# A change to a kernel

A Trainium2 kernel in Tile for eight cores. Each change is traced through the code before it is run; then its result is given, and at the end why.

## The inputs

From the reference program:

~~~python
kernel_name = 'mk_sandwich_d1_jaxref_r4_8dcafb'
~~~

The reference program's inputs, by name, type and shape, before any split over the cores:

~~~text
L0_attn_x: bfloat16 [2, 2048, 256]
L0_attn_norm_w: bfloat16 [256]
L0_attn_in_proj_w: bfloat16 [1024, 256]
L0_attn_conv_w: bfloat16 [512, 4]
L0_attn_conv_b: bfloat16 [512]
L0_attn_x_proj_w: bfloat16 [48, 512]
L0_attn_dt_proj_w: bfloat16 [512, 16]
L0_attn_dt_proj_b: bfloat16 [512]
L0_attn_A_log: bfloat16 [512, 16]
L0_attn_D: bfloat16 [512]
L0_attn_out_proj_w: bfloat16 [256, 512]
L0_ffn_w1_w: bfloat16 [1024, 256]
L0_ffn_w1_s: bfloat16 [1024]
L0_ffn_w2_w: bfloat16 [1024, 256]
L0_ffn_w2_s: bfloat16 [1024]
L0_ffn_h1_w: bfloat16 [1024, 1024]
L0_ffn_h1_s: bfloat16 [1024]
L0_ffn_h2_w: bfloat16 [1024, 1024]
L0_ffn_h2_s: bfloat16 [1024]
L0_ffn_w3_w: bfloat16 [256, 1024]
L0_ffn_w3_s: bfloat16 [256]
~~~

## The kernel

This version passes the check below. Lines that stand in the diff are not repeated here, as marked.

~~~python
import numpy as np
from concourse import mybir
import concourse.bass as bass
F = mybir.dt.float32
B = mybir.dt.bfloat16
AF = mybir.ActivationFunctionType
OP = mybir.AluOpType
G = [list(range(8))]
ALL = ("core_a", "core_b", "hbm")
NCH = 4
W = 64
CT = 8 * W
def input_shard_spec():
    return {
        "L0_attn_A_log": (("core_b", "hbm"), None),
        "L0_ffn_w1_w": (ALL, None),
        "L0_ffn_w1_s": (ALL,),
        "L0_ffn_w2_w": (ALL, None),
        "L0_ffn_w2_s": (ALL,),
        "L0_ffn_h1_w": (ALL, None),
        "L0_ffn_h1_s": (ALL,),
        "L0_ffn_h2_w": (ALL, None),
        "L0_ffn_h2_s": (ALL,),
        "L0_ffn_w3_w": (None, ALL),
    }
def kernel(tc, ins, outs):
    nc = tc.nc
    ins = {k: v[tuple(slice(None) for _ in v.shape)] for k, v in ins.items()}
    x = ins["L0_attn_x"]
    out = outs[0]
    pid = nc.partition_id()
    bat = pid // 4
    prev = (pid + 7) % 8
    bc_dram = [nc.dram_tensor("bc_dram0", [32, 2, 8, W], B), nc.dram_tensor("bc_dram1", [32, 6, 8, W], B)]
    from contextlib import ExitStack
    with ExitStack() as st:
        cst = st.enter_context(tc.sbuf_pool(name="cst", bufs=1))
        psY = st.enter_context(tc.psum_pool(name="psY", bufs=2))
        psF = st.enter_context(tc.psum_pool(name="psF", bufs=2))
        psS = st.enter_context(tc.psum_pool(name="psS", bufs=1))
        psB = st.enter_context(tc.psum_pool(name="psB", bufs=1))
        sc = st.enter_context(tc.sbuf_pool(name="sc", bufs=3))
        st.enter_context(tc.manual_schedule())
        ff = st.enter_context(tc.sbuf_pool(name="ff", bufs=2))
        pre_cm = tc.sbuf_pool(name="pre", bufs=1)
        pre = pre_cm.__enter__()
        def ps1():
            return psB.tile([128, 512], F, name="sb")
        def ps1p():
            return psS.tile([128, 512], F, name="s1")
        def ps2():
            return psF.tile([128, 2, 512], F, name="f2")
        ident = cst.tile([128, 128], B, name="ident")
        nc.gpsimd.memset(ident[:], 1.0)
        nc.gpsimd.affine_select(out=ident[:], in_=ident[:], compare_op=OP.is_equal, fill=0.0, base=0,
# ... lines 56 to 61 stand in the diff
        xh = pre.tile([6, 256], B, name="xh")
        xh2 = pre.tile([18, 256], B, name="xh2")
        wn = pre.tile([128, 8, 256], B, name="wn")
        cw = pre.tile([128, 4, 4], B, name="cw")
        def load_x(eng, b, c0, c1):
            xb = x[b].rearrange("(c r i) e -> i c r e", c=NCH, r=8)
            eng.dma_start(out=xt[b * W:(b + 1) * W, c0:c1, :].unsqueeze(2), in_=xb[:, c0:c1, bass.ds(pid, 1), :])
        def load_halo(eng, b, c):
            off = prev * W + (W - 3) if c == 0 else pid * W + (c * CT - 3)
# ... lines 71 to 82 stand in the diff
        mdr = nc.inline_tensor(mtab, name="mtab")
        nc.scalar.dma_start(out=msk[:], in_=mdr[bass.ds(pid, 1), :, :].rearrange("a p o -> (a p) o"))
        rows = pre.tile([6, 128], B, name="rows")
        nc.scalar.dma_start(out=rows[4:6, :], in_=ins["L0_attn_norm_w"].rearrange("(o p) -> o p", p=128))
        nc.scalar.dma_start(out=rows[0:4, :], in_=ins["L0_attn_D"].rearrange("(o p) -> o p", p=128))
        cb_row = pre.tile([1, 512], B, name="cb_row")
        nc.scalar.dma_start(out=cb_row[:], in_=ins["L0_attn_conv_b"].unsqueeze(0))
        xpn = pre.tile([48, 512], B, name="xpn")
        nc.sync.dma_start(out=xpn[:], in_=ins["L0_attn_x_proj_w"])
        dwn = pre.tile([128, 4, 16], B, name="dwn")
        nc.sync.dma_start(out=dwn[:], in_=ins["L0_attn_dt_proj_w"].rearrange("(o p) r -> p o r", p=128))
        db_row = pre.tile([1, 512], B, name="db_row")
        nc.sync.dma_start(out=db_row[:], in_=ins["L0_attn_dt_proj_b"].unsqueeze(0))
        al = pre.tile([128, 16], B, name="al")
        nc.sync.dma_start(out=al[:], in_=ins["L0_attn_A_log"])
        for b in range(2):
            load_x(nc.sync, b, 1, 4)
        for c in range(1, NCH):
            for b in range(2):
                load_halo(nc.sync, b, c)
        nc.sync.dma_start(out=wn[:, 4:8, :], in_=ins["L0_attn_in_proj_w"][512:1024, :].rearrange("(o p) i -> p o i", p=128))
        opn = pre.tile([128, 2, 512], B, name="opn")
        nc.sync.dma_start(out=opn[:], in_=ins["L0_attn_out_proj_w"].rearrange("(o p) d -> p o d", p=128))
        fs = pre.tile([6, 128], B, name="fs")
        for k, nm in enumerate(("w1_s", "w2_s", "h1_s", "h2_s")):
            nc.sync.dma_start(out=fs[k:k + 1, :], in_=ins["L0_ffn_" + nm].unsqueeze(0))
        nc.sync.dma_start(out=fs[4:6, :], in_=ins["L0_ffn_w3_s"].rearrange("(o p) -> o p", p=128))
        fw = pre.tile([128, 2, 256], B, name="fw")
        nc.sync.dma_start(out=fw[:, 0, :], in_=ins["L0_ffn_w1_w"])
        nc.sync.dma_start(out=fw[:, 1, :], in_=ins["L0_ffn_w2_w"])
        fh = pre.tile([128, 2, 1024], B, name="fh")
        nc.sync.dma_start(out=fh[:, 0, :], in_=ins["L0_ffn_h1_w"])
        nc.sync.dma_start(out=fh[:, 1, :], in_=ins["L0_ffn_h2_w"])
        f3 = pre.tile([128, 2, 128], B, name="f3")
        nc.sync.dma_start(out=f3[:], in_=ins["L0_ffn_w3_w"].rearrange("(o p) i -> p o i", p=128))
        A = cst.tile([128, 16], F, name="A")
        EPS1 = 1e-5
# ... lines 120 to 147 stand in the diff
        r1 = cst.tile([128, 5], F, name="r1")
        xn = cst.tile([128, NCH, 256], B, name="xn")
        def stats(src, np_, col):
            s6 = ff.tile([128, 6], F, name="s6")
            nc.vector.bn_stats(out=s6[:np_, :], in_=src)
            nc.vector.bn_aggr(out=mv[:np_, col, :], in_=s6[:np_, :])
        rr = pre.tile([128, 5], F, name="rr")
        rt = pre.tile([128, 5], F, name="rt")
        def rms_rstd(c0, c1):
            nc.vector.tensor_scalar(out=rt[:, c0:c1], in0=mv[:, c0:c1, 1], scalar1=1.0 + EPS2, scalar2=EPS1 * EPS2,
                                    op0=OP.mult, op1=OP.add)
            nc.gpsimd.tensor_tensor(out=rr[:, c0:c1], in0=rt[:, c0:c1], in1=mhalf[:, c0:c1], op=OP.pow)
        def normed(src, np_, col):
            h = ff.tile([128, 256], B, name="hb")
            nc.vector.tensor_scalar(out=h[:np_, :], in0=src, scalar1=mv[:np_, col, 0:1], scalar2=rr[:np_, col:col + 1],
                                    op0=OP.subtract, op1=OP.mult)
            return h
        def tok_T(c, h):
            p = ps1()
# ... lines 167 to 172 stand in the diff
        def halo_T(h, np_, c0, c1):
            p = ps1()
            pb = p[:].bitcast(B)
# ... lines 176 to 203 stand in the diff
                for o in range(2):
                    nc.tensor.matmul(p[:, o, :], lhsT=wn[:, q * 2 + o, kk * 128:(kk + 1) * 128],
                                     rhs=dg[:, q * 2 + o, :, :].rearrange("p a b -> p (a b)"), start=True, stop=True)
                if kk == 0:
                    nc.scalar.activation(out=wu[:, kk, q * 2:q * 2 + 2, :], in_=p[:], func=AF.Copy,
                                         scale=cols[:, 4 + kk:5 + kk])
                else:
# ... lines 211 to 218 stand in the diff
        for o in range(4):
            nc.tensor.transpose(pb[:, o * 48:(o + 1) * 48], xpn[:, o * 128:(o + 1) * 128], ident[0:48, 0:48])
        nc.scalar.copy(out=xpT[:].rearrange("p a b -> p (a b)"), in_=pb[:, 0:192])
        dwT = pre.tile([16, 4, 128], B, name="dwT")
        p = ps1()
        pb = p[:].bitcast(B)
        for o in range(4):
            nc.tensor.transpose(pb[0:16, o * 128:(o + 1) * 128], dwn[:, o, :], ident[:])
        nc.scalar.copy(out=dwT[:].rearrange("p a b -> p (a b)"), in_=pb[0:16, 0:512])
        uc = cst.tile([128, 4, NCH, 128], B, name="uc")
        sz = cst.tile([128, 4, NCH, 128], B, name="sz")
        def hview(kk, c0, c1, t):
            return hT[:, kk, c0:c1, :, t:t + W].rearrange("p c b t -> p (c b) t")
        def conv_mm(dst, o, c0, c1):
            n = 0
            for kk in range(2):
                for t in range(4):
                    nc.tensor.matmul(dst, lhsT=wu[:, kk, o, t * 128:(t + 1) * 128], rhs=hview(kk, c0, c1, t),
                                     start=(n == 0), stop=False)
                    n += 1
            w = (c1 - c0) * 128
            nc.tensor.matmul(dst, lhsT=cb_row[:, o * 128:(o + 1) * 128], rhs=ones[:, :w], start=False, stop=True)
        def dt_mm(dst, o, xdt, w):
            nc.tensor.matmul(dst, lhsT=dwT[:, o, :], rhs=xdt[:, :w], start=True, stop=False)
            nc.tensor.matmul(dst, lhsT=db_row[:, o * 128:(o + 1) * 128], rhs=ones[:, :w], start=False, stop=True)
        rA = [cst.tile([128, 8, 2, 1, W], B, name="rA0"), cst.tile([128, 8, 2, 3, W], B, name="rA1")]
        sA = [pre.tile([128, 8, 2, 1, W], B, name="sA0"), pre.tile([128, 8, 2, 3, W], B, name="sA1")]
        xbc = [cst.tile([32, 128], B, name="xbc0"), cst.tile([32, 384], B, name="xbc1")]
# ... lines 247 to 272 stand in the diff
            for o in range(4):
                nc.tensor.matmul(pd[0:16, :w], lhsT=xpT[:, o, 0:16],
                                 rhs=uc[:, o, c0:c1, :].rearrange("p c n -> p (c n)"), start=(o == 0), stop=(o == 3))
# ... lines 276 to 287 stand in the diff
                    nc.scalar.activation(out=ov, in_=v[:, o - o0, :].rearrange("p (c b i) -> p c b i", b=2, i=W),
                                         func=AF.Softplus)
# ... lines 290 to 296 stand in the diff
        opT = cst.tile([128, 4, 256], B, name="opT")
        ucd = cst.tile([128, 4, NCH, 128], B, name="ucd")
        def z_part():
            for kk in range(2):
                p = ps1()
# ... lines 302 to 319 stand in the diff
            for d in range(4):
# ... lines 321 to 337 stand in the diff
        wA = []
        def ffn_weights():
            fsc = cst.tile([128, 6], F, name="fsc")
# ... lines 341 to 347 stand in the diff
                nc.vector.tensor_scalar(out=fd[:, k, :], in0=ident[:], scalar1=fsc[:, k:k + 1], scalar2=None,
                                        op0=OP.mult)
            srcs = [(fw[:, 0, 0:128], 0), (fw[:, 0, 128:256], 0), (fw[:, 1, 0:128], 1), (fw[:, 1, 128:256], 1)]
            srcs += [(fh[:, 0, k * 128:(k + 1) * 128], 2) for k in range(8)]
            srcs += [(fh[:, 1, k * 128:(k + 1) * 128], 3) for k in range(8)]
            srcs += [(f3[:, 0, :], 4), (f3[:, 1, :], 5)]
            for g in range(0, 22, 4):
                p = ps1()
                m = min(4, 22 - g)
# ... lines 357 to 363 stand in the diff
            late = st.enter_context(tc.sbuf_pool(name="late", bufs=1))
            for i, (lo, hi) in enumerate(((0, 4), (4, 12), (12, 20), (20, 22))):
                t = late.tile([128, 8, hi - lo, 128], B, name="wA%d" % i)
# ... lines 367 to 374 stand in the diff
        yps = [None] * NCH
        NG = NCH * 4
        bbt, cbt, dbt, hst = {}, {}, {}, {}
        dat, hct = {}, {}
        def loc(c):
            return (0, 0) if c == 0 else (1, c - 1)
        def load_bc(s):
            if s >= NG:
                return
            c, g = divmod(s, 4)
            part, k = loc(c)
            for d, q, nm in ((bbt, 0, "bb"), (cbt, 1, "cb")):
                t = sc.tile([128, 4, CT], B, name=nm)
                src = bc_dram[part][q * 16 + g * 4:q * 16 + g * 4 + 4, bass.ds(bat + 2 * k, 1), :, :]
                nc.sync.dma_start(out=t[:], in_=src.rearrange("n s r i -> n (s r i)").unsqueeze(0)
                                  .to_broadcast([128, 4, CT]))
                d[s] = t
        def rview(c, q):
            part, k = loc(c)
            return rA[part][:, :, q, k, :]
        def emit_exp(q):
# ... lines 396 to 402 stand in the diff
            return s % 5 == 2
        def emit_db(s, k):
            if s >= NG:
                return
            c, g = divmod(s, 4)
            if k == 0:
                dbt[s] = sc.tile([128, 4, 8, W], B, name="db", bufs=2)
            bv = bbt[s][:].rearrange("p n (r i) -> p n r i", r=8)
            if on_pool(s):
                nc.gpsimd.tensor_tensor(out=dbt[s][:, k, :, :], in0=bv[:, k, :, :], in1=rview(c, 1), op=OP.mult)
            elif k == 1:
                nc.vector.tensor_tensor(out=dbt[s][:], in0=bv,
                                        in1=rview(c, 1).unsqueeze(1).to_broadcast([128, 4, 8, W]), op=OP.mult)
        def emit_scan(q):
            s, k = divmod(q, 4)
            c, g = divmod(s, 4)
            n = g * 4 + k
            if k == 0:
                hst[s] = sc.tile([128, 4, CT], B, name="hs", bufs=2)
            nc.vector.tensor_tensor_scan(
                out=hst[s][:, k, :], data0=dat.pop(q)[:].rearrange("p r i -> p (r i)"),
                data1=dbt[s][:, k, :, :].rearrange("p r i -> p (r i)"),
                initial=state[:, n:n + 1], op0=OP.mult, op1=OP.add)
        def emit_hc(q):
            s, k = divmod(q, 4)
            c, g = divmod(s, 4)
            t = sc.tile([128, CT], B, name="hc", bufs=6)
            nc.gpsimd.tensor_tensor(out=t[:], in0=hst[s][:, k, :], in1=cbt[s][:, k, :], op=OP.mult)
            hct[q] = t
            if k == 3 and c < NCH - 1:
                nc.gpsimd.tensor_copy(out=state[:, g * 4:g * 4 + 4], in_=hst[s][:, :, CT - 1])
        def emit_ysum(q):
            if q < 0:
                return
            c, n = divmod(q, 16)
            if n == 0:
# ... lines 439 to 445 stand in the diff
            nc.vector.bn_stats(out=s6[:], in_=src)
            nc.vector.bn_aggr(out=m[:], in_=s6[:])
            e = ff.tile([128, 1], F, name="e1")
# ... lines 449 to 467 stand in the diff
                                    in1=sz[:, :, c, :].rearrange("p o (b i) -> p b o i", b=2), op=OP.mult)
            po = ps1p()
            nc.tensor.matmul(po[:, :256], lhsT=ident[:], rhs=xn[:, c, :], start=True, stop=False)
            for o in range(4):
                nc.tensor.matmul(po[:, :256], lhsT=ucd[:, o, c, :], rhs=opT[:, o, :], start=False, stop=False)
# ... lines 473 to 484 stand in the diff
            nc.vector.tensor_scalar(out=hb[:], in0=x1[:], scalar1=m[:, 0:1], scalar2=r[:], op0=OP.subtract, op1=OP.mult)
            pt_ = ps1p()
# ... lines 487 to 540 stand in the diff
                    out=out[b, c * CT:(c + 1) * CT, :].rearrange("(r i) e -> i r e", r=8),
                    in_=og[b * W:(b + 1) * W, :, :])
# ... lines 543 to 557 stand in the diff
            ready["pre"] = True
            yield from z_part()
# ... lines 560 to 596 stand in the diff
~~~

## The check

Each version is built for the chip and then run in the instruction-level simulator with its race detector on. The run must end, and the outputs must be finite and agree with the reference within bounds. A version can fail by a data race, a semaphore race, a deadlock, NaN or inf, wrong values, a read of memory that it has not written, or a refusal by the build. The simulator fills memory that was never written with NaN and refuses most reads of bytes that still belong to an earlier tile. Tile gives a tile its slot at its first write; tiles of one tag take their slots in the order in which the code first writes them, while other ready work may be reordered; a deadlock over slots is found when the kernel is built.

## Change 1, to the kernel above

~~~diff
--- before.py
+++ after.py
@@ -56,6 +56,8 @@
                                 pattern=[[-1, 128]], channel_multiplier=1)
         mhalf = cst.tile([128, 8], F, name="mhalf")
         nc.gpsimd.memset(mhalf[:], -0.5)
+        wsrc = pre.tile([128, 512], B, name="wsrc")
+        nc.vector.memset(wsrc[:], 0.0)
         ones = cst.tile([1, 512], B, name="ones")
         nc.vector.memset(ones[:], 1.0)
         xt = cst.tile([128, NCH, 256], B, name="xt")
@@ -71,12 +73,17 @@
             s = c * 2 + b if c == 0 else c * 2 + b - 2
             t = xh if c == 0 else xh2
             eng.dma_start(out=t[3 * s:3 * s + 3, :], in_=x[b, bass.ds(off, 3), :])
+        nc.gpsimd.dma_start(out=cw[:], in_=ins["L0_attn_conv_w"].rearrange("(o p) k -> p o k", p=128))
         load_x(nc.sync, 0, 0, 1)
         load_x(nc.scalar, 1, 0, 1)
-        nc.scalar.dma_start(out=cw[:], in_=ins["L0_attn_conv_w"].rearrange("(o p) k -> p o k", p=128))
-        load_halo(nc.sync, 0, 0)
+        nc.sync.dma_start(out=wn[:, 0:4, :], in_=ins["L0_attn_in_proj_w"][0:512, :].rearrange("(o p) i -> p o i", p=128))
+        load_halo(nc.scalar, 0, 0)
         load_halo(nc.scalar, 1, 0)
-        nc.sync.dma_start(out=wn[:, 0:4, :], in_=ins["L0_attn_in_proj_w"][0:512, :].rearrange("(o p) i -> p o i", p=128))
+        act0 = pre.tile([1, 8], B, name="act0")
+        nc.scalar.activation(out=act0[:], in_=ones[:, 0:8], func=AF.Silu)
+        for k in range(12):
+            p = ps2()
+            nc.tensor.matmul(p[:, 0, :], lhsT=ident[:], rhs=wsrc[:], start=True, stop=True)
         msk = pre.tile([6, 1], F, name="msk")
         mtab = np.ones((8, 6, 1), np.float32)
         mtab[0, 0:6] = 0.0
@@ -120,28 +127,33 @@
         EPS2 = 1.1920928955078125e-07
         bg = []
         busy = [False]
-        def tick():
-            for it in list(bg):
-                try:
-                    next(it)
-                except StopIteration:
-                    bg.remove(it)
+        now = [0.0]
+        def spawn(it, front=False):
+            bg.insert(0 if front else len(bg), [it, now[0]])
+        def tick(dt):
+            now[0] += dt
+            for e in list(bg):
+                while e[1] <= now[0]:
+                    try:
+                        e[1] = max(e[1], now[0] - 0.7) + next(e[0])
+                    except StopIteration:
+                        bg.remove(e)
+                        break
         def drain(it):
             for _ in it:
                 pass
-        def exchange(dst, src, stream, **kw):
+        def exchange(dst, src, stream, lat=3.5, **kw):
             while busy[0]:
-                yield
+                yield 0.5
             busy[0] = True
             cm = tc.collective(replica_groups=G, shared_outs=[dst], sems=1, stream=stream)
             cc = cm.__enter__()
             n = cc.remote_dma_broadcast_einops(dst, src, remote_sem=cc.sems[0], **kw)
-            for _ in range(EXW[0]):
-                yield
+            yield lat
             cc.wait_inc(cc.sems[0], n, acquire=[dst])
             cm.__exit__(None, None, None)
             busy[0] = False
-        EXW = [0]
+        ready = {}
         mv = pre.tile([128, 5, 2], F, name="mv")
         nc.gpsimd.memset(mv[:], 1.0)
         hT = pre.tile([128, 2, NCH, 2, W + 3], B, name="hT")
@@ -167,6 +179,7 @@
             pb = p[:].bitcast(B)
             for kk in range(2):
                 nc.tensor.transpose(pb[:, kk * 128:(kk + 1) * 128], h[:, kk * 128:(kk + 1) * 128], ident[:])
+            yield 1.5
             nc.vector.tensor_copy(
                 out=hT[:, :, c, :, 3:],
                 in_=pb[:, 0:256].rearrange("p (k b i) -> p k b i", k=2, b=2))
@@ -176,28 +189,31 @@
             for kk in range(2):
                 nc.tensor.transpose(pb[:, kk * np_:(kk + 1) * np_], h[:np_, kk * 128:(kk + 1) * 128],
                                     ident[0:np_, 0:np_])
+            yield 1.5
             nc.vector.tensor_copy(out=hT[:, :, c0:c1, :, 0:3].rearrange("p k c b t -> p k (c b) t"),
                                   in_=pb[:, 0:2 * np_].rearrange("p (k s t) -> p k s t", k=2, t=3))
         cols = cst.tile([128, 6], F, name="cols")
         dg = pre.tile([128, 4, 4, 128], B, name="dg")
-        def mk_dg(o):
-            nc.vector.tensor_tensor(
+        def mk_dg(o, eng):
+            eng.tensor_tensor(
                 out=dg[:, o, :, :], in0=ident[:].unsqueeze(1).to_broadcast([128, 4, 128]),
                 in1=cw[:, o, :].unsqueeze(2).to_broadcast([128, 4, 128]), op=OP.mult)
         wu = pre.tile([128, 2, 4, 512], B, name="wu")
         wz = pre.tile([128, 2, 512], B, name="wz")
-        for o in range(4):
-            mk_dg(o)
+        mk_dg(2, nc.gpsimd)
+        stats(xt[:, 0, :], 128, 1)
+        stats(xh[:, :], 6, 0)
+        mk_dg(0, nc.vector)
+        rms_rstd(0, 2)
+        mk_dg(1, nc.vector)
+        mk_dg(3, nc.gpsimd)
+        nc.vector.tensor_tensor(out=rr[0:6, 0:1], in0=rr[0:6, 0:1], in1=msk[:, :], op=OP.mult)
+        h0 = normed(xt[:, 0, :], 128, 1)
+        hh0 = normed(xh[:, :], 6, 0)
         p = ps1()
         pb = p[:].bitcast(B)
         nc.tensor.transpose(pb[:, 0:6], rows[:, :], ident[0:6, 0:6])
         nc.vector.tensor_copy(out=cols[:], in_=pb[:, 0:6])
-        stats(xt[:, 0, :], 128, 1)
-        stats(xh[:, :], 6, 0)
-        rms_rstd(0, 2)
-        nc.vector.tensor_tensor(out=rr[0:6, 0:1], in0=rr[0:6, 0:1], in1=msk[:, :], op=OP.mult)
-        h0 = normed(xt[:, 0, :], 128, 1)
-        hh0 = normed(xh[:, :], 6, 0)
         for q in range(2):
             for kk in range(2):
                 p = ps2()
@@ -211,8 +227,8 @@
                     nc.vector.tensor_scalar(out=wu[:, kk, q * 2:q * 2 + 2, :], in0=p[:], scalar1=cols[:, 4 + kk:5 + kk],
                                             scalar2=None, op0=OP.mult)
             if q == 0:
-                tok_T(0, h0)
-                halo_T(hh0, 6, 0, 1)
+                drain(tok_T(0, h0))
+                drain(halo_T(hh0, 6, 0, 1))
         xpT = pre.tile([128, 4, 48], B, name="xpT")
         p = ps1()
         pb = p[:].bitcast(B)
@@ -247,26 +263,25 @@
         def pre_main(part):
             c0, c1 = (0, 1) if part == 0 else (1, 4)
             w = (c1 - c0) * 128
-            def run(mm, fin):
+            def run(mm, fin, cost):
                 if part == 0:
                     p = ps1()
                     v = p[:].rearrange("p (o n) -> p o n", o=4)
                     for o in range(4):
                         mm(v[:, o, :], o)
-                    yield
                     fin(v, 0, 4)
                 else:
+                    ps = [ps2(), ps2()]
+                    for o in range(4):
+                        mm(ps[o // 2][:, o % 2, :w], o)
+                        yield cost
+                    yield 0.7
                     for q in range(2):
-                        p = ps2()
-                        for o in range(2):
-                            mm(p[:, o, :w], q * 2 + o)
-                            yield
-                        yield
-                        fin(p[:, :, :w], q * 2, q * 2 + 2)
+                        fin(ps[q][:, :, :w], q * 2, q * 2 + 2)
             yield from run(lambda d, o: conv_mm(d, o, c0, c1),
                            lambda v, o0, o1: nc.scalar.activation(
-                               out=uc[:, o0:o1, c0:c1, :].rearrange("p o c n -> p o (c n)"), in_=v, func=AF.Silu))
-            yield
+                               out=uc[:, o0:o1, c0:c1, :].rearrange("p o c n -> p o (c n)"), in_=v, func=AF.Silu), 2.0)
+            yield 3.0
             xdt = pre.tile([16, w], B, name="xdt%d" % part)
             p = ps2()
             pd, pc = p[:, 0, :], p[:, 1, :]
@@ -276,12 +291,14 @@
             for o in range(4):
                 nc.tensor.matmul(pc[0:32, :w], lhsT=xpT[:, o, 16:48],
                                  rhs=uc[:, o, c0:c1, :].rearrange("p c n -> p (c n)"), start=(o == 0), stop=(o == 3))
-            yield
+            yield 2.5
             nc.vector.tensor_copy(out=xdt[:], in_=pd[0:16, :w])
             nc.vector.tensor_copy(out=xbc[part][:], in_=pc[0:32, :w])
             sv = sA[part][:].rearrange("p (b o) q c i -> p q o c b i", b=2)
+            yield 0.7
             yield from exchange(bc_dram[part][:], xbc[part][:].rearrange("p (s i) -> p s i", i=W), "bc",
                                 repeat="R n s i -> S n s R i")
+            ready["bc%d" % part] = True
             def fin_dt(v, o0, o1):
                 for o in range(o0, o1):
                     ov = sv[:, 0, o, :, :, :]
@@ -290,7 +307,8 @@
                     (nc.vector if part == 0 else nc.gpsimd).tensor_tensor(
                         out=sv[:, 1, o, :, :, :], in0=ov,
                         in1=uc[:, o, c0:c1, :].rearrange("p c (b i) -> p c b i", b=2), op=OP.mult)
-            yield from run(lambda d, o: dt_mm(d, o, xdt, w), fin_dt)
+            yield from run(lambda d, o: dt_mm(d, o, xdt, w), fin_dt, 0.7)
+            yield 4.0 if part else 0
             yield from exchange(rA[part][:].rearrange("p r q c i -> p r (q c i)"),
                                 sA[part][:].rearrange("p r q c i -> p r (q c i)"), "a2a",
                                 rearrange="R p S f -> S p R f")
@@ -302,18 +320,20 @@
                 for o in range(4):
                     nc.tensor.matmul(p[:, o * 128:(o + 1) * 128], lhsT=wn[:, 4 + o, kk * 128:(kk + 1) * 128],
                                      rhs=ident[:], start=True, stop=True)
-                yield
+                yield 1.2
                 nc.scalar.activation(out=wz[:, kk, :], in_=p[:], func=AF.Copy, scale=cols[:, 4 + kk:5 + kk])
+            ps = [ps2(), ps2()]
             for q in range(2):
-                yield
-                p = ps2()
+                yield 1.4
                 for o in range(2):
                     for kk in range(2):
-                        nc.tensor.matmul(p[:, o, :], lhsT=wz[:, kk, (q * 2 + o) * 128:(q * 2 + o + 1) * 128],
+                        nc.tensor.matmul(ps[q][:, o, :], lhsT=wz[:, kk, (q * 2 + o) * 128:(q * 2 + o + 1) * 128],
                                          rhs=hview(kk, 0, 4, 3), start=(kk == 0), stop=(kk == 1))
-                yield
-                nc.scalar.activation(out=sz[:, q * 2:q * 2 + 2, :, :].rearrange("p o c n -> p o (c n)"), in_=p[:],
+            yield 2.0
+            for q in range(2):
+                nc.scalar.activation(out=sz[:, q * 2:q * 2 + 2, :, :].rearrange("p o c n -> p o (c n)"), in_=ps[q][:],
                                      func=AF.Silu)
+            yield 3.5
         def misc():
             p = ps1()
             pb = p[:].bitcast(B)
@@ -321,17 +341,17 @@
                 for o in range(2):
                     nc.tensor.transpose(pb[:, d * 256 + o * 128: d * 256 + (o + 1) * 128],
                                         opn[:, o, d * 128:(d + 1) * 128], ident[:])
-            yield
+            yield 1.4
             nc.scalar.copy(out=opT[:].rearrange("p a b -> p (a b)"), in_=pb[:, :])
             t = pre.tile([128, 4], F, name="t4")
             nc.vector.tensor_scalar(out=t[:], in0=mv[:, 1:5, 1], scalar1=EPS1, scalar2=None, op0=OP.add)
             nc.gpsimd.tensor_tensor(out=r1[:, 0:4], in0=t[:], in1=mhalf[:, 0:4], op=OP.pow)
             for o in range(4):
-                yield
+                yield 1.4
                 nc.vector.scalar_tensor_tensor(out=ucd[:, o, :, :], in0=uc[:, o, :, :], scalar=cols[:, o:o + 1],
                                                in1=sz[:, o, :, :], op0=OP.mult, op1=OP.mult)
             for c in range(NCH):
-                yield
+                yield 1.4
                 nc.vector.tensor_scalar(out=xn[:, c, :], in0=xt[:, c, :], scalar1=mv[:, c + 1, 0:1],
                                         scalar2=r1[:, c:c + 1], op0=OP.subtract, op1=OP.mult)
         fT = cst.tile([128, 22, 128], B, name="fT")
@@ -341,7 +361,7 @@
             p = ps1()
             pb = p[:].bitcast(B)
             nc.tensor.transpose(pb[:, 0:6], fs[:, :], ident[0:6, 0:6])
-            yield
+            yield 1.4
             nc.vector.tensor_copy(out=fsc[:], in_=pb[:, 0:6])
             fd = pre.tile([128, 6, 128], B, name="fd")
             for k in range(6):
@@ -357,7 +377,7 @@
                 for k in range(m):
                     s, d = srcs[g + k]
                     nc.tensor.matmul(p[:, k * 128:(k + 1) * 128], lhsT=s, rhs=fd[:, d, :], start=True, stop=True)
-                yield
+                yield 1.4
                 nc.scalar.copy(out=fT[:, g:g + m, :].rearrange("p a b -> p (a b)"), in_=p[:, 0:m * 128])
         def ffn_gather():
             pre_cm.__exit__(None, None, None)
@@ -367,8 +387,9 @@
                 wA.append(t)
             for i, (lo, hi) in enumerate(((0, 4), (4, 12), (12, 20), (20, 22))):
                 yield from exchange(wA[i][:].rearrange("p r a b -> p r (a b)"),
-                                    fT[:, lo:hi, :].rearrange("p a b -> p (a b)"), "w", repeat="R p f -> S p R f")
-                yield
+                                    fT[:, lo:hi, :].rearrange("p a b -> p (a b)"), "w", repeat="R p f -> S p R f",
+                                    lat=8.0 if hi - lo == 8 else 3.5)
+                ready["w%d" % i] = True
         state = cst.tile([128, 16], F, name="state")
         nc.gpsimd.memset(state[:], 0.0)
         yr = [None] * NCH
@@ -396,7 +417,7 @@
             if q >= NG * 4:
                 return
             c, n = divmod(q, 16)
-            t = sc.tile([128, 8, W], F, name="da", bufs=8)
+            t = sc.tile([128, 8, W], F, name="da", bufs=14)
             nc.scalar.activation(out=t[:], in_=rview(c, 0), func=AF.Exp, scale=A[:, n:n + 1])
             dat[q] = t
         def on_pool(s):
@@ -439,7 +460,7 @@
                 yps[c] = psY.tile([128, CT], F, name="yps")
             nc.tensor.matmul(yps[c][:], lhsT=ident[:], rhs=hct.pop(q)[:], start=(n == 0), stop=(n == 15))
             if n == 15:
-                bg.insert(0, post(c))
+                spawn(post(c), front=True)
         def rstd(src):
             s6 = ff.tile([128, 6], F, name="s6")
             m = ff.tile([128, 2], F, name="m2")
@@ -449,19 +470,19 @@
             nc.vector.tensor_scalar(out=e[:], in0=m[:, 1:2], scalar1=EPS1, scalar2=None, op0=OP.add)
             r = ff.tile([128, 1], F, name="rs")
             nc.gpsimd.tensor_tensor(out=r[:], in0=e[:], in1=mhalf[:, 0:1], op=OP.pow)
-            yield
-            yield
+            yield 2.1
             return m, r
         def post(c):
+            yield 1.4
             ys = ff.tile([128, 8, W], B, name="ys")
             nc.scalar.copy(out=ys[:].rearrange("p r i -> p (r i)"), in_=yps[c][:])
-            yield
+            yield 1.0
             yrt = ff.tile([128, 8, W], B, name="yr")
             yield from exchange(yrt[:], ys[:], "y", rearrange="R p S f -> S p R f")
-            yield
-            while ready.get("post"):
-                yield
-            ready["post"] = True
+            yield 0.3
+            while ready.get("half1"):
+                yield 0.7
+            ready["half1"] = True
             g = ff.tile([128, 4, 2, W], B, name="g")
             nc.vector.tensor_tensor(out=g[:].rearrange("p o b i -> p b o i"),
                                     in0=yrt[:].rearrange("p (b o) i -> p b o i", b=2),
@@ -473,12 +494,12 @@
             for o in range(4):
                 nc.tensor.matmul(po[:, :256], lhsT=g[:, o, :, :].rearrange("p b i -> p (b i)"), rhs=opT[:, o, :],
                                  start=False, stop=(o == 3))
-            yield
+            yield 2.5
             m1, ra = yield from rstd(po[:, :256])
-            x1 = ff.tile([128, 256], F, name="x1")
+            x1 = ff.tile([128, 256], F, name="x1", bufs=4)
             nc.vector.scalar_tensor_tensor(out=x1[:], in0=po[:, :256], scalar=ra[:], in1=xt[:, c, :],
                                            op0=OP.mult, op1=OP.add)
-            k1 = ff.tile([128, 1], F, name="k1")
+            k1 = ff.tile([128, 1], F, name="k1", bufs=4)
             nc.vector.tensor_tensor(out=k1[:], in0=m1[:, 0:1], in1=ra[:], op=OP.mult)
             m, r = yield from rstd(x1[:])
             hb = ff.tile([128, 256], B, name="hb")
@@ -487,54 +508,59 @@
             pb_ = pt_[:].bitcast(B)
             for kk in range(2):
                 nc.tensor.transpose(pb_[:, kk * 128:(kk + 1) * 128], hb[:, kk * 128:(kk + 1) * 128], ident[:])
-            yield
-            hbT = ff.tile([128, 2, 128], B, name="hbT")
+            yield 1.5
+            hbT = ff.tile([128, 2, 128], B, name="hbT", bufs=4)
             nc.vector.tensor_copy(out=hbT[:].rearrange("p a b -> p (a b)"), in_=pb_[:, 0:256])
-            while "w" not in ready:
-                yield
+            ready["half1"] = False
+            while ready.get("half2") or "w0" not in ready:
+                yield 0.7
+            ready["half2"] = True
             w12, wh1, wh2, w3 = wA
             p1 = psF.tile([128, 8, 128], F, name="f2")
             p2 = psF.tile([128, 8, 128], F, name="f2")
-            for o in range(8):
-                for kk in range(2):
-                    nc.tensor.matmul(p1[:, o, :], lhsT=w12[:, o, kk, :], rhs=hbT[:, kk, :], start=(kk == 0), stop=(kk == 1))
-            yield
-            for o in range(8):
-                for kk in range(2):
-                    nc.tensor.matmul(p2[:, o, :], lhsT=w12[:, o, 2 + kk, :], rhs=hbT[:, kk, :], start=(kk == 0), stop=(kk == 1))
+            for h, pp in ((0, p1), (2, p2)):
+                for o in range(8):
+                    for kk in range(2):
+                        nc.tensor.matmul(pp[:, o, :], lhsT=w12[:, o, h + kk, :], rhs=hbT[:, kk, :], start=(kk == 0),
+                                         stop=(kk == 1))
+                yield 1.4
             a1 = ff.tile([128, 8, 128], B, name="a1")
             nc.scalar.activation(out=a1[:], in_=p1[:], func=AF.Silu)
-            yield
-            yield
+            yield 3.0
             nc.vector.tensor_tensor(out=a1[:], in0=a1[:], in1=p2[:], op=OP.mult)
             prev_a = a1
-            for wgt in (wh1, wh2):
+            yield 1.4
+            for wi, wgt in ((1, wh1), (2, wh2)):
+                while "w%d" % wi not in ready:
+                    yield 0.7
                 ph = psF.tile([128, 8, 128], F, name="f2")
                 for o in range(8):
                     for kk in range(8):
                         nc.tensor.matmul(ph[:, o, :], lhsT=wgt[:, o, kk, :], rhs=prev_a[:, kk, :],
                                          start=(kk == 0), stop=(kk == 7))
-                    if o in (2, 5):
-                        yield
-                yield
+                    yield 0.7
+                yield 0.7
                 a2 = ff.tile([128, 8, 128], B, name="a2")
                 nc.scalar.activation(out=a2[:], in_=ph[:], func=AF.Gelu)
                 prev_a = a2
-                yield
-            pq = ps1p()
+                yield 2.5
+            while "w3" not in ready:
+                yield 0.7
+            pq = ps1()
             for kk in range(8):
                 nc.tensor.matmul(pq[:, :256], lhsT=prev_a[:, kk, :], rhs=w3[:, kk, :, :].rearrange("p a b -> p (a b)"),
                                  start=(kk == 0), stop=(kk == 7))
-            yield
+            ready["half2"] = False
+            yield 2.0
             m, r = yield from rstd(pq[:, :256])
             k2 = ff.tile([128, 1], F, name="k2")
             nc.vector.scalar_tensor_tensor(out=k2[:], in0=m[:, 0:1], scalar=r[:], in1=k1[:], op0=OP.mult, op1=OP.add)
             f = ff.tile([128, 256], F, name="fo")
             nc.vector.scalar_tensor_tensor(out=f[:], in0=pq[:, :256], scalar=r[:], in1=x1[:], op0=OP.mult, op1=OP.add)
-            ready["post"] = False
             ob = ff.tile([128, 256], B, name="ob")
             nc.vector.tensor_scalar(out=ob[:], in0=f[:], scalar1=k2[:], scalar2=None, op0=OP.subtract)
             og = ff.tile([128, 8, 256], B, name="og")
+            yield 0.7
             yield from exchange(og[:], ob[:], "o", repeat="R p f -> S p R f")
             for b in range(2):
                 nc.sync.dma_start(
@@ -543,15 +569,13 @@
         def rest_norms():
             for c in range(1, NCH):
                 stats(xt[:, c, :], 128, c + 1)
-                yield
+                yield 0.7
             stats(xh2[:, :], 18, 0)
             rms_rstd(0, 5)
-            yield
-            yield
+            yield 2.0
             for c in range(1, NCH):
-                tok_T(c, normed(xt[:, c, :], 128, c + 1))
-                yield
-            halo_T(normed(xh2[:, :], 18, 0), 18, 1, 4)
+                yield from tok_T(c, normed(xt[:, c, :], 128, c + 1))
+            yield from halo_T(normed(xh2[:, :], 18, 0), 18, 1, 4)
         def background():
             yield from rest_norms()
             yield from pre_main(1)
@@ -560,37 +584,41 @@
             yield from misc()
             yield from ffn_weights()
             yield from ffn_gather()
-            ready["w"] = True
-        ready = {}
         drain(pre_main(0))
         nc.scalar.activation(out=A[:], in_=al[:], func=AF.Exp)
         nc.vector.tensor_scalar(out=A[:], in0=A[:], scalar1=-1.0, scalar2=None, op0=OP.mult)
-        EXW[0] = 2
-        bg.append(background())
+        spawn(background())
         LAG = 3
-        load_bc(0)
-        load_bc(1)
-        for q in range(4):
-            emit_exp(q)
-            emit_db(0, q)
+        AHEAD = 10
+        nl = ne = 0
+        def need(key):
+            while key not in ready:
+                tick(0.7)
         for q in range(NG * 4):
             s, k = divmod(q, 4)
-            if k == 0:
-                load_bc(s + 2)
-            emit_exp(q + 4)
+            while nl <= min(s + 2, NG - 1) and (nl < 4 or "bc1" in ready or nl <= s + 1):
+                if nl >= 4:
+                    need("bc1")
+                load_bc(nl)
+                nl += 1
+            if q == 0:
+                for i in range(4):
+                    emit_exp(i)
+                    emit_db(0, i)
+                ne = 4
+            if q >= 12:
+                need("pre")
+            for i in range(2):
+                if ne < min(q + AHEAD, NG * 4) and (ne < 16 or "pre" in ready):
+                    emit_exp(ne)
+                    ne += 1
+            tick(0.7)
             emit_scan(q)
             emit_hc(q)
             emit_db(s + 1, k)
             emit_ysum(q - LAG)
-            tick()
-            tick()
-            if q < 10:
-                tick()
-            elif q == 10:
-                while "pre" not in ready:
-                    tick()
+            tick(0.7)
         for q in range(NG * 4 - LAG, NG * 4):
             emit_ysum(q)
-        EXW[0] = 0
         while bg:
-            tick()
+            tick(0.7)
~~~

### Trace

**Step 1. The diff, hunk by hunk.**
- `wsrc` (pre, 1 KiB) is zeroed on the Vector engine.
- `cw` moves to the gpsimd queue, and the `wn` and halo loads are reordered. `act0` is added, along with 12 matmuls into tag `f2`.
- `tick` takes a time step. `spawn`, `now` and `lat` are new. `ready` moves up and `EXW` goes.
- `tok_T` and `halo_T` become generators with `yield 1.5`.
- `mk_dg` takes an engine, and stats, norms and `cols` are reordered.
- `pre_main`, `z_part`, `misc` and `ffn_weights` hold two `f2` tiles or yield costs. `bc1`, `pre` and `w0..w3` are keys in `ready`.
- `da` goes from 8 to 14 bufs; `x1`, `k1` and `hbT` go to 4.
- `post` has two locks, `half1` and `half2`. `pq` moves from `s1` to `sb`.
- The main loop gets `need`, `nl`, `ne`, `AHEAD = 10` and two ticks of 0.7 per `q`.

**Step 2. Warm-up matmuls.** `nc.tensor.matmul(p[:, 0, :], lhsT=ident[:], rhs=wsrc[:], ...)` reads `ident` (memset and affine_select earlier) and `wsrc` (memset earlier). Its output is 512 fp32, one bank, as the Trainium skill's PSUM page allows. Nobody reads those tiles, and later `f2` users open with `start=True`. `act0` reads `ones`, which is memset above it.

**Step 3. Early reorder.** Is `dg` complete before use? `mk_dg` runs for 2, 0, 1 and 3 before the `wu` loop. `cw` is loaded before all four, and gpsimd touches only SBUF here. `h0` and `hh0` are two live `hb` tiles in 2 bufs, read by the two `drain` calls. `cols` is copied before the `wu` loop. Closed.

**Step 4. Space.** `cst` is 34816 B, `sc` 75776 (with `da` at 14 × 2048), `ff` 33216 and `pre` about 46464. `late`, at 45056, replaces `pre`. The sum is about 190300 B against about 208 KiB usable, so it fits.

**Step 5. Scheduler arithmetic.** `e[1] = max(e[1], now[0] - 0.7) + next(e[0])` needs a number from every yield. The printed generators all give one, including `yield 4.0 if part else 0`. A due entry lies within 0.7 of `now`, so the clamp does not bite and each generator's times add up exactly.

**Step 6. Main-loop buffers.**
- `da`: at `q`, `ne` is at most `q + 10`, so at most 10 tiles are live in 14 bufs. `ne` stops at 16 until `pre`. At q=12 `need("pre")` runs first, then `ne` becomes 18.
- `bb`/`cb`: at s=2, `nl` reaches 4 and stops without `bc1`. At s=3, `4 <= s + 1` holds, so `need("bc1")` runs and slot 4 loads. `emit_db(4, 0)` follows at q=12, after both needs.
- The last trip, q=63, finds `ne` at 64.

**Step 7. Locks and PSUM in `post`.** `po` is last read by `x1`, before `pt_` takes the only `s1` slot. `pq` is read through about 4.1 after `half2` is freed, while the next `pq` comes more than 20 later. Background's last `sb` use precedes `w3`. `m2` and `rs` have at most one live tile per half. No slot cycle shows.

**Step 8. Is everything `post(0)` reads already written?** Within `half1` it reads `sz`, then `rhs=xn[:, c, :]`, `ucd[:, o, c, :]` and `opT`. Those are written by `z_part` and `misc` in `background()`. The lines ahead of these reads are `yield 1.4`, `yield 1.0`, the `"y"` exchange, `yield 0.3` and `while ready.get("half1")`. None of them names `misc`; only the order of ticks decides.

Background from its spawn at 0:
- rest_norms: 3 × 0.7 + 2.0 + 3 × 1.5 + 1.5 = 10.1.
- `pre_main(1)`: 4 × 2.0 + 0.7 + 3.0 + 2.5 + 0.7 + 3.5 = 18.4, so `bc1` at 28.5.
- Then 4 × 0.7 + 0.7 + 4.0 + 3.5 = 11.0, so `pre` at 39.5.

The main loop reaches q=12 at 12 × 1.4 = 16.8. It then ticks inside both needs until `now` is 39.9, the first multiple of 0.7 past 39.5.

**Step 9. Background after `pre`.** `z_part` writes `sz` at 39.5 + 2.4 + 2.8 + 2.0 = 46.7, and ends at 50.2 after `yield 3.5`. `misc` then writes:
- `opT` at 51.6;
- `ucd[:, 0..3]` at 53.0, 54.4, 55.8 and 57.2;
- `xn[:, 0]` at 58.6.

**Step 10. `post(0)` on the same clock.** q=12 starts its own ticks at 39.9, so q=18 starts at 48.3. After its first tick `now` is 49.0, and `emit_ysum(15)` hits `n == 15` and spawns `post(0)` there. It runs as follows:
- 49.7: first call; next due 50.4.
- 50.4: copies `ys`; next due 51.4.
- 51.8: enters the exchange. `busy[0]` is False because `pre_main(1)` ended and `ffn_gather` is far off. Due 51.4 + 3.5 = 54.9.
- 55.3: emits the wait, then `yield 0.3` makes it due at 55.2, already past, so it goes on in this tick.

`half1` is unset. `g` reads `sz`, written at 46.7, which is sound. Then comes `nc.tensor.matmul(po[:, :256], lhsT=ident[:], rhs=xn[:, c, :], start=True, stop=False)` at 55.3.

**Step 11. The consequence.** No line has written `xn` by then; its first write is emitted at 58.6. In that tick the front-inserted post runs before background, whose latest `misc` write is `ucd[:, 1]` at 54.4. `ucd[:, 2]` and `ucd[:, 3]` are missing as well. The gap for `xn` is 3.3, more than four ticks, so rounding does not close it. Tile orders a read only after writes already emitted, so no dependency can rescue it.

The earlier code had 15 resumptions from `pre` to `xn[:, 0]`, and two ticks per `q` from q=10. The new costs, with `need("pre")` at q=12, lost that lead.

**Step 12. Remaining places.** `w12` waits for `w0`, and `wh1`, `wh2` and `w3` each wait for their own key. `pre` closes only after `misc` and `ffn_weights`. These hold.

**Step 13. Weighing.** One fault stands, and it follows from the host-side emission order, so it is the same on every schedule and core. The forecast is that the `po` matmul of `post(0)` reads `xn` before anything writes it, so the version fails as a read of unwritten memory. NaN in the output would be the later form if that read were let through.

Verdict before the run: it reads memory that it has not written, or goes out of bounds (chance of passing: 5 in 100).

### Result

The version read memory that it had not written, or went out of bounds.

~~~text
concourse.bass_interp.WorkerFailure: Worker process crashed during simulation: 1 (exit code 1), 2 (exit code 1), 3 (exit code 1), 4 (exit code 1), 5 (exit code 1), 6 (exit code 1), 7 (exit code 1), 8 (exit code 1)
Worker 1 raised RuntimeError: Attempt to read data for sbuf tensor xn_218 (id: 32) accessed memory that's uninitialized
(The other workers' errors are in this exception's `raised`, and on stderr.)
~~~

## Trying a fix

Steps 8 to 11 found this fault. `xn` in the message is what the first `po` matmul of `post(0)` reads at 55.3, while `misc` first writes it at 58.6; workers 1 to 8 all crash, as the order is made on the host. A repair must make `post` wait until `misc` has emitted `xn`, `ucd` and `opT`.

~~~diff
--- before.py
+++ after.py
@@ -481,5 +481,5 @@
             yield from exchange(yrt[:], ys[:], "y", rearrange="R p S f -> S p R f")
             yield 0.3
-            while ready.get("half1"):
+            while ready.get("half1") or "misc" not in ready:
                 yield 0.7
             ready["half1"] = True
@@ -583,4 +583,5 @@
             yield from z_part()
             yield from misc()
+            ready["misc"] = True
             yield from ffn_weights()
             yield from ffn_gather()
~~~

The key is set only after `z_part` and `misc` end, near 62.8, so every read in the first half of `post` follows its write. `post(0)` waits with `busy[0]` clear and no `s1` or `f2` tile, so background can advance. Its `yr` tile lives longer, but `post(1)` is spawned only near 71.4 and the tag has 2 slots. No space is added. The later `w` exchanges delay `post(1)`; a fault there, hidden so far, is the main risk. Chance of passing: 82 in 100.

The patched version passed the check.

The pass confirms that the missing order was the fault. It confirms none of the tries' clock values, and the patched version was not run on a chip. The patch cures it and keeps the change. `post(0)` reads only `xn[:, 0]`, so waiting for the whole of `misc` gives up its overlap with the other three `xn` writes. "must make `post` wait" is too strong: a `need("misc")` before `emit_ysum(15)` would also give the order.

## Why change 1 failed

Emission follows generator resumptions, as `tick` shows, and Tile orders a read only after writes already emitted. A tile passed between two generators therefore needs a flag, or a count or call order that always holds.

Before the change a count of ticks protected these lines. From `pre` to the first `xn` write took 12 resumptions, and q=11 to q=17 gave 14 ticks before `post(0)` was spawned.

A chip would be harmed, since the matmul would take stale SBUF bytes (not run).

The trace in hindsight. The forecast before change 1 was run was right, and steps 8 to 11 decided it: recounting both generators gives the same values.

Step 11 is false in "15 resumptions from `pre` to `xn[:, 0]`". The old `z_part` has six yields, and `misc` has one, then four, then one before that write, making 12.

Step 6 is one value of `s` late in "at s=2, `nl` reaches 4": `nl` reaches 4 at s=1 and is only held there at s=2, and at s=3 slot 5 loads together with slot 4. Its conclusion stands. The `sc` figure in step 4, the `da` counts in step 6 and the 4.1 in step 7 hold on recount.

The first result settles the doubt of step 8, but its simulated run does not reach the instructions behind the later lock of step 7 or the keys of step 12. The patched version ran through those and passed. The missing `ucd` writes were part of the same fault, and the repair covers them.

To carry over. When a change re-times cooperative generators that emit instructions, check for each tile one generator reads and another writes whether a flag forces the write to be emitted first. If only yield costs do, add both up on one clock.
